# A change to a kernel

A Trainium2 kernel in Tile for eight cores. Each change is traced through the code before it is run; then its result is given, and at the end why.

## The inputs

From the reference program:

~~~python
kernel_name = 'mk_adaln_d1_jaxref_r4_ee8f5a'
_drawn_inputs = setup_float32
def setup_float32(seed: int=0):
    np.random.seed(seed)
    _w = jnp.asarray
    def _L0_attn_setup():
        import jax, jax.numpy as jnp
        import numpy as np
        DIM = 256
        HEADS = 16
        HEAD_DIM = DIM // HEADS
        SCALE = float(HEAD_DIM ** (-0.25))
        ROPE_BASE = 10000.0
        def apply_rope(x):
            B, N, H, D = x.shape
            half = D // 2
            inv_freq = 1.0 / ROPE_BASE ** (jnp.arange(half, dtype=jnp.float32) / half)
            freqs = jnp.arange(N, dtype=jnp.float32)[:, None] * inv_freq[None, :]
            cos = jnp.cos(freqs)[None, :, None, :].astype(x.dtype)
            sin = jnp.sin(freqs)[None, :, None, :].astype(x.dtype)
            x1, x2 = (x[..., :half], x[..., half:])
            return jnp.concatenate([x1 * cos - x2 * sin, x1 * sin + x2 * cos], axis=-1)
        key = jax.random.key(0)
        k1, k2, k3 = jax.random.split(key, 3)
        x = jax.random.normal(k1, (4, 1024, DIM), dtype=jnp.float32)
        w_qkv = jax.random.normal(k2, (DIM, 3 * DIM), dtype=jnp.float32) * 0.02
        w_out = jax.random.normal(k3, (DIM, DIM), dtype=jnp.float32) * 0.02
        return {'x': x, 'w_qkv': w_qkv, 'w_out': w_out}
    _L0_attn_in = _L0_attn_setup()
    def _L0_ffn_setup():
        import jax, jax.numpy as jnp
        import numpy as np
        B, S, D, H, E = (2, 512, 256, 1024, 8)
        key = jax.random.key(0)
        k0, k1, k2, k3 = jax.random.split(key, 4)
        x = jax.random.normal(k0, (B, S, D), dtype=jnp.float32)
        router_w = jax.random.normal(k1, (E, D), dtype=jnp.float32) * 0.02
        w1 = jax.random.normal(k2, (E, D, H), dtype=jnp.float32) * 0.02
        w2 = jax.random.normal(k3, (E, H, D), dtype=jnp.float32) * 0.02
        return {'x': x, 'router_w': router_w, 'w1': w1, 'w2': w2}
    _L0_ffn_in = _L0_ffn_setup()
    _L0_c = _w((lambda *s: np.random.randn(*s).astype(np.float32) * 0.05)(8, 256))
    _L0_wmod = _w((lambda *s: np.random.randn(*s).astype(np.float32) * 0.05)(256, 6 * 256) * 256 ** (-0.5))
    _d = {'L0_attn_x': _L0_attn_in['x'], 'L0_attn_w_qkv': _L0_attn_in['w_qkv'], 'L0_attn_w_out': _L0_attn_in['w_out'], 'L0_ffn_router_w': _L0_ffn_in['router_w'], 'L0_ffn_w1': _L0_ffn_in['w1'], 'L0_ffn_w2': _L0_ffn_in['w2'], 'L0_c': _L0_c, 'L0_wmod': _L0_wmod}
    _x0 = _d['L0_attn_x']
    _d['L0_attn_x'] = jax.random.normal(jax.random.fold_in(jax.random.key(0), 1), (8, 512, 256), dtype=_x0.dtype)
    del _x0
    return _d
def setup_float32(seed=0):
    import zlib
    import numpy as np
    out = dict(_drawn_inputs(seed))
    spreads = {}
    factors = {'L0_attn_w_qkv': 8.0,
     'L0_attn_w_out': 8.0,
     'L0_ffn_router_w': 3.299,
     'L0_ffn_w1': 2.946,
     'L0_ffn_w2': 2.867,
     'L0_c': 2.839,
     'L0_wmod': 2.832}
    for name, (base, spread) in spreads.items():
        noise = np.random.default_rng([zlib.crc32(name.encode()), seed]).standard_normal(out[name].shape)
        drawn = base * np.exp(spread * noise) if base else spread * noise
        out[name] = jnp.asarray(drawn.astype(out[name].dtype))
    for name, factor in factors.items():
        out[name] = (out[name] * factor).astype(out[name].dtype)
    return out
def setup_inputs():
    return {k: jnp.asarray(v).astype(jnp.bfloat16) for k, v in setup_float32(0).items()}
~~~

## The kernel

This version passes the check below. Parts that the changes do not touch are left out, as marked.

~~~python
import contextlib
import numpy as np
import concourse.bass as bass
import concourse.tile as tile
from concourse import mybir
from concourse.kernels.custom_comms.operand import get_peer_info
from concourse.libnrt import PhysicalAddress, logical_to_physical_core_id
F32 = mybir.dt.float32
I32 = mybir.dt.int32
U32 = mybir.dt.uint32
BF16 = mybir.dt.bfloat16
ALU = mybir.AluOpType
ACT = mybir.ActivationFunctionType
AX = mybir.AxisListType
P = 128
NT = 4
H = 16
E = 8
# ... lines 19 to 39 stand in the diff
def _consts():
    import ml_dtypes
    p = np.arange(P)
    cols = {}
    cols["ident"] = np.eye(P)
    cols["tri"] = (p[:, None] <= p[None, :]).astype(np.float32)
    cols["tris"] = (p[:, None] < p[None, :]).astype(np.float32)
    cols["ones"] = np.ones((P, P))
    cols["kident"] = -1000 * np.eye(P)
    cols["iota"] = np.broadcast_to(np.arange(CAP)[None, :], (P, CAP))
    bd = np.zeros((P, 8, 17))
    for h in range(8):
        bd[16 * h : 16 * h + 16, h, :] = 1
    cols["bd"] = bd.reshape(P, 136)
    inv = 1.0 / 10000.0 ** (np.arange(8, dtype=np.float32) / 8)
    fr = np.arange(512, dtype=np.float32)[:, None] * inv[None, :].astype(np.float32)
    co, si = 0.5 * np.cos(fr), 0.5 * np.sin(fr)
# ... lines 57 to 59 left out
    cols = {k: cols[k] for k in ("ident", "ones", "cos", "sin", "bd", "tri", "tris", "kident", "iota")}
# ... lines 61 to 79 left out
    return cb, off, cf, foff
def kernel(tc, ins, outs):
    nc = tc.nc
    x_d = ins["L0_attn_x"][0]
    c_d = ins["L0_c"]
    out_d = outs[0]
    cb_np, off, cf_np, foff = _consts()
    cb_d = nc.inline_tensor(cb_np, name="kconst_b")
# ... lines 88 to 94 stand in the diff
        xv = x_d.rearrange("(i p) d -> p i d", p=P)
        nc.sync.dma_start(out=xb[:, 0:2], in_=xv[:, 0:2])
        ccol = wp.tile([P, 2], BF16, name="ccol")
        nc.scalar.dma_start(out=ccol[:], in_=c_d[0, :].rearrange("(k p) -> p k", p=P))
        cb = wp.tile([P, cb_np.shape[1]], BF16, name="cb")
        nc.gpsimd.dma_start(out=cb[:, 0:256], in_=cb_d[:, 0:256])
        nc.sync.dma_start(out=xb[:, 2:4], in_=xv[:, 2:4])
        wm = fr.tile([P, 2, 1536], BF16, name="wm")
        wmv = ins["L0_wmod"].rearrange("(k p) n -> p k n", p=P)
        nc.sync.dma_start(out=wm[:, :, 0:512], in_=wmv[:, :, 0:512])
        wqkv = fr.tile([P, 2, 768], BF16, name="wqkv")
# ... lines 106 to 109 left out
        cf = wp.tile([P, cf_np.shape[1]], F32, name="cf")
        nc.gpsimd.dma_start(out=cf[:], in_=cf_d[:, :])
        nc.sync.dma_start(out=wm[:, :, 512:1536], in_=wmv[:, :, 512:1536])
        wo = fr.tile([P, 2, 256], BF16, name="wo")
        nc.sync.dma_start(out=wo[:], in_=ins["L0_attn_w_out"].rearrange("(k p) n -> p k n", p=P))
        rw = wp.tile([E, 256], BF16, name="rw")
        nc.sync.dma_start(out=rw[:], in_=ins["L0_ffn_router_w"][:, :])
        w1 = wp.tile([P, E, 2, 1024], BF16, name="w1")
        w2 = wp.tile([P, E, 8, 256], BF16, name="w2")
# ... lines 119 to 126 left out
        qT = fr.tile([P, 2, 512], BF16, name="qT")
        kE = fr.tile([P, 2, 512], BF16, name="kE")
        kO = fr.tile([P, 2, 512], BF16, name="kO")
        hT = fr.tile([P, 2, 512], BF16, name="hT")
        vx = [fr.tile([P, H, 17], BF16, name=f"vx{i}") for i in range(NT)]
        for i in range(NT):
            nc.gpsimd.memset(vx[i][:, :, 16:17], 1.0)
        eps = wp.tile([P, 1], F32, name="eps")
# ... lines 135 to 141 stand in the diff
        wog = fr.tile([P, 2, 256], BF16, name="wog")
        mv1 = fr.tile([P, NT, 2], F32, name="mv1")
        mv2 = fr.tile([P, NT, 2], F32, name="mv2")
        rs1 = fr.tile([P, NT], F32, name="rs1")
        rs2 = fr.tile([P, NT], F32, name="rs2")
        lg = wp.tile([P, NT, E], F32, name="lg")
        mx = wp.tile([P, NT, 8], F32, name="mx")
        m2 = wp.tile([P, NT, 8], F32, name="m2")
        mk = wp.tile([P, NT, E], F32, name="mk")
        sel = wp.tile([P, NT, E], BF16, name="sel")
        pc = wp.tile([P, NT, 2 * E], F32, name="pc")
        pos, cw = pc[:, :, 0:E], pc[:, :, E : 2 * E]
# ... lines 154 to 160 stand in the diff
        Pm = wp.tile([P, NT, E, CAP], BF16, name="Pm")
        tt = {}
# ... lines 163 to 175 stand in the diff
                return fn
            V, A, G, M = nc.vector, nc.scalar, nc.gpsimd, nc.tensor
            sil = wp.tile([P, 2], F32, name="sil")
            silh = wp.tile([P, 2], BF16, name="silh")
            sill = wp.tile([P, 2], F32, name="sill")
            en = wp.tile([P, 2], F32, name="en")
            silR = fr.tile([P, 2, 2, P], BF16, name="silR")
            @op
            def en0():
                A.activation(out=en[:], in_=ccol[:], func=ACT.Exp, scale=-1.0)
            @op
            def si1():
                V.tensor_scalar(en[:], en[:], 1.0, None, ALU.add)
            @op
            def si2():
                V.reciprocal(en[:], en[:])
            @op
            def si3():
                V.tensor_tensor(sil[:], en[:], ccol[:], ALU.mult)
            @op
            def si4():
                V.tensor_copy(silh[:], sil[:])
            @op
            def sl():
                V.tensor_tensor(sill[:], sil[:], silh[:], ALU.subtract)
            @op
            def sr():
# ... lines 203 to 205 left out
            def mod_mm(pair):
                t = pmm.tile([P, 4], F32, name="mc_ps", tag="mm")
                tt["mc", pair] = t
                for vi in range(2):
                    v = (0, 1, 3, 4)[2 * pair + vi]
                    for dh in range(2):
                        for k in range(2):
                            M.matmul(
                                t[:, 2 * vi + dh : 2 * vi + dh + 1],
                                lhsT=wm[:, k, v * 256 + dh * P : v * 256 + dh * P + P],
# ... lines 216 to 219 left out
            def mod_out(pair):
                t = tt["mc", pair]
                V.tensor_scalar(mcol[:, 2 * pair + 1], t[:, 2:4], 1.0, None, ALU.add)
                V.tensor_copy(mcol[:, 2 * pair], t[:, 0:2])
            for pair in range(2):
                ops[f"mc{pair}"] = lambda pair=pair: mod_mm(pair)
                ops[f"mo{pair}"] = lambda pair=pair: mod_out(pair)
            gab = fr.tile([P, 256], F32, name="gab")
            gs = fr.tile([P, 256], F32, name="gs")
            gc = wp.tile([P, 256], F32, name="gc")
            gs1 = wp.tile([P, 256], F32, name="gs1")
            gab1 = wp.tile([P, 256], F32, name="gab1")
            def gate_mm(gi, pool, tag):
# ... lines 233 to 235 left out
                for hl in range(2):
                    for k in range(2):
                        M.matmul(
# ... lines 239 to 246 left out
            def gp():
                gate_mm(0, pmm, "mm")
            @op
            def ga():
                A.activation(out=gab[:], in_=tt["g", 0][:], func=ACT.Abs, scale=2.0)
            @op
            def gsg():
                V.tensor_scalar(gs[:], tt["g", 0][:], 0.0, 0.5, ALU.is_ge, ALU.subtract)
            @op
            def gb():
                V.scalar_tensor_tensor(gB[:, 0], gab[:], 0.5, gs[:], ALU.max, ALU.mult)
            @op
            def gp1():
                gate_mm(1, pS, "S")
            @op
            def gc1():
                A.copy(gc[:], tt["g", 1][:])
                A.activation(out=gab1[:], in_=tt["g", 1][:], func=ACT.Abs, scale=2.0)
            def gate1():
                V.tensor_scalar(gs1[:], gc[:], 0.0, 0.5, ALU.is_ge, ALU.subtract)
                V.scalar_tensor_tensor(gB[:, 1], gab1[:], 0.5, gs1[:], ALU.max, ALU.mult)
            for k in range(2):
                ops[f"wo{k}"] = lambda k=k: G.tensor_tensor(wog[:, k], wo[:, k], gB[:, 0], ALU.mult)
            @op
            def rt():
                t = tt["r", 0] = ptr.tile([P, 2, E], BF16, name="r_ps", tag="tr")
                for k in range(2):
                    M.transpose(t[:, k, :], rw[:, k * P : k * P + P], C("ident")[0:E, 0:E])
            @op
            def rc():
                V.tensor_copy(rwT[:], tt["r", 0][:])
            @op
            def rsc():
                for k in range(2):
                    V.tensor_scalar(rwS[:, k], rwT[:, k], mcol[:, 3, k : k + 1], None, ALU.mult)
            @op
            def rb():
                t = tt["b", 0] = ptr.tile([1, 2, E], F32, name="b_ps", tag="tr")
# ... lines 285 to 291 stand in the diff
                V.tensor_copy(brow[:], tt["b", 0][:])
            @op
            def rb2():
                t = tt["b", 1] = ptr.tile([P, 2, E], F32, name="b2_ps", tag="tr")
                M.matmul(
                    t[:].rearrange("p a b -> p (a b)"),
                    lhsT=onesf[0:1, :],
                    rhs=brow[:].rearrange("p a b -> p (a b)"),
                    start=True,
                    stop=True,
# ... lines 302 to 308 stand in the diff
            def aggr(key, mv, i):
                V.bn_aggr(mv[:, i, :], tt["st" + key, i][:])
            def rstd1(key, mv, i):
                t = T("lnv" + key, [P, 1], F32, ("lnv" + key, i))
                A.activation(out=t[:], in_=mv[:, i, 1:2], func=ACT.Ln, bias=eps[:])
            def rstd2(key, rs, i):
                A.activation(out=rs[:, i : i + 1], in_=tt["lnv" + key, i][:], func=ACT.Exp, scale=-0.5)
            def tile_ops(i):
                tsl = slice(i * P, i * P + P)
                state = {"first": True, "left": 4}
                def zs():
                    stats("1", i, xb[:, i, :])
                def zm():
                    aggr("1", mv1, i)
                def zl():
                    rstd1("1", mv1, i)
                def zr():
                    rstd2("1", rs1, i)
                def z():
                    t = T("z1", [P, 256], BF16, ("z1", i))
                    V.tensor_scalar(t[:], xb[:, i, :], mv1[:, i, 0:1], rs1[:, i : i + 1], ALU.subtract, ALU.mult)
                def tp():
                    t = tt["tp", i] = ptr.tile([P, 2, P], BF16, name="t_ps", tag="tr")
                    for k in range(2):
                        M.transpose(t[:, k, :], tt["z1", i][:, k * P : k * P + P], C("ident"))
                def ha():
                    V.tensor_scalar(
                        hT[:, 0, tsl], tt["tp", i][:, 0, :], mcol[:, 1, 0:1], mcol[:, 0, 0:1], ALU.mult, ALU.add
                    )
                def haa():
                    A.activation(
                        out=hT[:, 0, tsl],
                        in_=tt["tp", i][:, 0, :],
# ... lines 342 to 345 left out
                def hbv():
                    V.tensor_scalar(
                        hT[:, 1, tsl], tt["tp", i][:, 1, :], mcol[:, 1, 1:2], mcol[:, 0, 1:2], ALU.mult, ALU.add
                    )
                def hb():
                    A.activation(
                        out=hT[:, 1, tsl],
                        in_=tt["tp", i][:, 1, :],
# ... lines 354 to 357 left out
                def qk():
                    t = tt["qk", i] = pmm.tile([P, 512], F32, name="qk_ps", tag="mm")
                    for k in range(2):
                        M.matmul(t[:], lhsT=hT[:, k, tsl], rhs=wqkv[:, k, 0:512], start=(k == 0), stop=(k == 1))
                def qkb():
                    t = T("qkb", [P, 32, 2, 8], BF16, ("qkb", i))
                    A.copy(t[:].rearrange("p a b c -> p (a b c)"), tt["qk", i][:])
                def v():
                    t = tt["v", i] = pmm.tile([P, 256], F32, name="v_ps", tag="mm")
                    for k in range(2):
                        M.matmul(t[:], lhsT=hT[:, k, tsl], rhs=wqkv[:, k, 512:768], start=(k == 0), stop=(k == 1))
                def vc():
                    A.copy(vx[i][:, :, 0:16], tt["v", i][:].rearrange("p (h d) -> p h d", d=16))
                def vcv():
                    V.tensor_copy(vx[i][:, :, 0:16], tt["v", i][:].rearrange("p (h d) -> p h d", d=16))
                def t1(V=V):
                    cosb = C("cos")[:, i * 16 : i * 16 + 16].unsqueeze(1).broadcast_to([P, 32, 16])
                    t = T("t1", [P, 32, 16], BF16, ("t1", i))
                    V.tensor_tensor(t[:], tt["qkb", i][:].rearrange("p a b c -> p a (b c)"), cosb, ALU.mult)
                def rot(hf, eng):
                    if ("t2", i) not in tt:
                        T("t2", [P, 32, 2, 8], BF16, ("t2", i))
                    sinb = C("sin")[:, i * 16 + 8 * hf : i * 16 + 8 * hf + 8].unsqueeze(1).broadcast_to([P, 32, 8])
                    eng.tensor_tensor(tt["t2", i][:, :, hf], tt["qkb", i][:, :, 1 - hf], sinb, ALU.mult)
                def ta():
                    rot(0, G)
                def tb():
                    rot(1, G)
                def tva():
                    rot(0, V)
                def tvb():
                    rot(1, V)
                def zz(V=V):
                    a = tt["t1", i][:].rearrange("p a b -> p (a b)")
                    V.tensor_tensor(a, a, tt["t2", i][:].rearrange("p a b c -> p (a b c)"), ALU.add)
                def ex():
                    t = T("ex", [P, 512], BF16, ("ex", i))
                    A.activation(out=t[:], in_=tt["t1", i][:].rearrange("p a b -> p (a b)"), func=ACT.Exp)
                def rl():
                    a = tt["t1", i][:].rearrange("p a b -> p (a b)")
                    V.tensor_scalar(tt["t2", i][:].rearrange("p a b c -> p (a b c)"), a, 0.0, None, ALU.max)
                def rla():
                    a = tt["t1", i][:].rearrange("p a b -> p (a b)")
                    A.activation(out=tt["t2", i][:].rearrange("p a b c -> p (a b c)"), in_=a, func=ACT.Relu)
                def em():
                    V.tensor_scalar(tt["ex", i][:], tt["ex", i][:], 1.0, None, ALU.min)
                def ph(V=V):
                    e = tt["ex", i]
                    V.tensor_tensor(e[:], e[:], tt["t2", i][:].rearrange("p a b c -> p (a b c)"), ALU.add)
                def st():
                    for half in range(2):
                        M.matmul(
                            st_ps[:, half, :],
                            lhsT=tt["ex", i][:, 256 + half * P : 256 + half * P + P],
# ... lines 412 to 414 left out
                            skip_group_check=True,
                        )
                def bd():
                    t = T("bd", [P, 2, 136], BF16, ("bd", i))
                    V.tensor_tensor(t[:], st_ps[:], C("bd").unsqueeze(1).broadcast_to([P, 2, 136]), ALU.mult)
                def kt():
                    t = tt["k", i] = ptr.tile([P, 2, P], BF16, name="k_ps", tag="tr")
                    for k in range(2):
                        M.transpose(t[:, k, :], tt["ex", i][:, 256 + k * P : 256 + k * P + P], C("ident"))
                def qt():
                    t = tt["q", i] = ptr.tile([P, 2, P], BF16, name="q_ps", tag="tr")
                    for k in range(2):
                        M.transpose(t[:, k, :], tt["ex", i][:, k * P : k * P + P], C("ident"))
                def qc():
                    A.copy(qT[:, :, tsl], tt["q", i][:])
                def qcv():
                    V.tensor_copy(qT[:, :, tsl], tt["q", i][:])
                def ke():
                    V.tensor_scalar(kE[:, :, tsl], tt["k", i][:], Fc("me"), None, ALU.mult)
                def ko():
                    V.tensor_scalar(kO[:, :, tsl], tt["k", i][:], Fc("mo"), None, ALU.mult)
                def kea():
                    A.activation(out=kE[:, :, tsl], in_=tt["k", i][:], func=ACT.Copy, scale=Fc("me"))
                def koa():
                    A.activation(out=kO[:, :, tsl], in_=tt["k", i][:], func=ACT.Copy, scale=Fc("mo"))
                def S(h):
                    for j in (2 * h, 2 * h + 1):
                        tt["S", i, j] = pS.tile([P, 4, P], F32, name="S", tag="S")
                    for idx in range(4):
                        half, par = idx // 2, idx % 2
                        for j in (2 * h, 2 * h + 1):
                            M.matmul(
                                tt["S", i, j][:, idx, :],
# ... lines 448 to 452 left out
                def mv_(j):
                    sm = tt["sm", i, j] = fs.tile([P, 4, P], BF16, name="sm", bufs=10)
                    V.tensor_tensor(
                        sm[:], tt["S", i, j][:], C("tri").unsqueeze(1).broadcast_to([P, 4, P]), ALU.mult
                    )
                def ma(j):
                    sm = tt["sm", i, j] = fs.tile([P, 4, P], BF16, name="sm", bufs=10)
                    A.copy(sm[:], tt["S", i, j][:])
                def mg(j):
                    sm = tt["sm", i, j]
                    G.affine_select(
# ... lines 464 to 471 left out
                def vi():
# ... lines 473 to 475 left out
                    for half in range(2):
                        M.matmul(
                            t[:, half * 8 : half * 8 + 8, :].rearrange("p a b -> p (a b)"),
                            lhsT=qT[:, half, tsl],
                            rhs=tt["bd", i - 1][:, half, :],
                            start=(half == 0),
                            stop=False,
                            skip_group_check=True,
                        )
                    state["first"] = False
                def av(j):
                    state["left"] -= 1
                    for idx in range(4):
                        half, par = idx // 2, idx % 2
                        h = half * 8 + 2 * j + par
                        M.matmul(
# ... lines 492 to 496 left out
                            skip_group_check=True,
                        )
                        state["first"] = False
                def dn():
                    t = T("dn", [P, H], F32, ("dn", i))
                    V.tensor_scalar(t[:], tt["o", i][:, :, 16], 1e-6, None, ALU.max)
                def dr():
                    t = tt["dn", i]
                    V.reciprocal(t[:], t[:])
                def ob():
                    o = T("ob", [P, 256], BF16, ("ob", i))
                    V.tensor_tensor(
                        o[:].rearrange("p (h d) -> p h d", d=16),
                        tt["o", i][:, :, 0:16],
                        tt["dn", i][:].unsqueeze(2).broadcast_to([P, H, 16]),
                        ALU.mult,
                    )
                def ot():
                    t = tt["ot", i] = ptr.tile([P, 2, P], BF16, name="ot_ps", tag="tr")
                    for k in range(2):
                        M.transpose(t[:, k, :], tt["ob", i][:, k * P : k * P + P], C("ident"))
                def oc():
                    t = T("oT", [P, 2, P], BF16, ("oT", i))
                    A.copy(t[:], tt["ot", i][:])
                def ocv():
                    t = T("oT", [P, 2, P], BF16, ("oT", i))
                    V.tensor_copy(t[:], tt["ot", i][:])
                def a():
                    t = tt["a", i] = pmm.tile([P, 256], F32, name="a_ps", tag="mm")
                    M.matmul(t[:], lhsT=C("ident"), rhs=xb[:, i, :], start=True, stop=False)
                    for k in range(2):
                        M.matmul(t[:], lhsT=tt["oT", i][:, k, :], rhs=wog[:, k, :], start=False, stop=(k == 1))
                def xc():
                    A.copy(x1[:, i, :], tt["a", i][:])
                def xcv():
                    V.tensor_copy(x1[:, i, :], tt["a", i][:])
                def xs():
                    stats("2", i, tt["a", i][:])
                def xm():
                    aggr("2", mv2, i)
                def xl():
                    rstd1("2", mv2, i)
                def xr():
                    rstd2("2", rs2, i)
# ... lines 541 to 550 stand in the diff
                def z2a():
                    A.activation(
                        out=z2b[:, i], in_=x1[:, i], func=ACT.Identity, scale=rs2[:, i : i + 1], bias=tt["nm", i][:]
                    )
                def zt():
                    t = tt["zt", i] = ptr.tile([P, 2, P], F32, name="zt_ps", tag="tr")
                    for dh in range(2):
                        dsl = slice(dh * P, dh * P + P)
                        M.matmul(t[:, dh], lhsT=xb[:, i, dsl], rhs=C("ident"), start=True, stop=False)
                        for k in range(2):
                            M.matmul(
                                t[:, dh], lhsT=wog[:, k, dsl], rhs=tt["oT", i][:, k, :], start=False, stop=(k == 1)
                            )
                def zc():
                    t = T("zT", [P, 2, P], F32, ("zT", i))
                    A.copy(t[:], tt["zt", i][:])
                def zcv():
                    t = T("zT", [P, 2, P], F32, ("zT", i))
                    V.tensor_copy(t[:], tt["zt", i][:])
                def l():
                    t = tt["l", i] = pmm.tile([P, E], F32, name="l_ps", tag="mm")
                    for k in range(2):
# ... lines 573 to 584 stand in the diff
                    )
                def ty():
                    V.tensor_copy(m2[:, i, 0:2], mx[:, i, 0:2])
                def tm():
                    V.match_replace(mk[:, i], m2[:, i], lg[:, i], 3.0e38)
                def ts():
                    V.tensor_scalar(sel[:, i], mk[:, i], 2.9e38, None, ALU.is_ge)
                def pp():
                    t = tt["pp", i] = pmm.tile([P, E], F32, name="pos_ps", tag="mm")
                    for j in range(i + 1):
                        M.matmul(
                            t[:],
                            lhsT=C("tris") if j == i else C("ones"),
                            rhs=sel[:, j],
                            start=(j == 0),
                            stop=False,
                        )
# ... lines 602 to 615 stand in the diff
                for h in range(2):
                    ops[f"S.{i}.{h}"] = lambda h=h: S(h)
                for j in range(4):
                    for n, fn in (("mv", mv_), ("ma", ma), ("mg", mg), ("av", av)):
# ... lines 620 to 630 stand in the diff
                        mybir.EngineType.PE,
                        mybir.EngineType.DVE,
                        mybir.EngineType.Activation,
                        mybir.EngineType.Pool,
                    }
                )
            )
            for name in ORDER.split():
                ops[name]()
        es.close()
        bp = es.enter_context(tc.sbuf_pool(name="bp", bufs=1, reuse_waits="tile"))
        posB = bp.tile([P, E, 512], BF16, name="posB")
        cwB = bp.tile([P, E, 512], BF16, name="cwB")
        posB2 = bp.tile([P, 4, 512], BF16, name="posB2")
        cwB2 = bp.tile([P, 4, 512], BF16, name="cwB2")
        mine = bp.tile([P, NT, 256], BF16, name="mine")
        every = [bp.tile([P, 7, 256], BF16, name=f"every{i}") for i in range(NT)]
        ysb = bp.tile([P, 12, 256], BF16, name="ysb")
        PT = bp.tile([P, 12, 512], BF16, name="PT")
        ss = wp.tile([P, NT], F32, name="ss")
        pcr = wp.tile([2 * E, 512], BF16, name="pcr")
# ... lines 652 to 681 stand in the diff
                for dh in range(2):
                    if dh == 1 and e == 0:
                        A.activation(
                            out=xe[:, dh],
                            in_=src[dh],
                            func=ACT.Identity,
                            scale=mcol[:, 3, dh : dh + 1],
                            bias=mcol[:, 2, dh : dh + 1],
                        )
                        continue
                    V.tensor_scalar(
                        xe[:, dh], src[dh], mcol[:, 3, dh : dh + 1], mcol[:, 2, dh : dh + 1], ALU.mult, ALU.add
                    )
            def up(e):
                ht = hts[e] = sp.tile([P, 8, CAP], BF16, name="ht", bufs=4)
                for mp in range(4):
                    h_ps = ph.tile([P, 2, CAP], F32, name="h_ps", tag="h_ps")
                    for mm in range(2):
                        m = mp * 2 + mm
                        for k in range(2):
                            M.matmul(
                                h_ps[:, mm],
                                lhsT=w1[:, e, k, m * P : m * P + P],
                                rhs=xes[e][:, k],
# ... lines 706 to 709 left out
            def down(e):
                y_ps = py.tile([P, 256], F32, name="y_ps", tag="y")
                for m in range(8):
                    M.matmul(y_ps[:], lhsT=hts[e][:, m, 0:P], rhs=w2[:, e, m], start=(m == 0), stop=(m == 7))
                V.tensor_tensor(ysb[:, e], y_ps[:], gB[:, 1], ALU.mult)
            def down_pair(g):
                y2_ps = py.tile([P, 256], F32, name="y2_ps", tag="y")
                for m in range(8):
                    for hf in range(2):
                        M.matmul(
                            y2_ps[64 * hf : 64 * hf + 64, :],
                            lhsT=hts[2 * g + hf][:, m, P:CAP],
# ... lines 722 to 725 left out
                V.tensor_tensor(ysb[:, 8 + g], y2_ps[:], gB[:, 1], ALU.mult)
            def place(s, X=V):
# ... lines 728 to 730 left out
                X.tensor_tensor(PT[:, s], eq[:], cbb, ALU.mult)
            def rows():
                t = py.tile([2 * E, 512], F32, name="row_ps", tag="y")
                for i in range(NT):
                    M.transpose(t[:, i * P : i * P + P], pc[:, i], Fc("identf"))
                A.copy(pcr[:], t[:])
                nc.sync.dma_start(out=pcd[:, :], in_=pcr[:])
            def spread():
                for k, (main, pair) in enumerate(((posB, posB2), (cwB, cwB2))):
                    nc.sync.dma_start(
                        out=main[:].rearrange("p e t -> p (e t)"),
                        in_=pcd[k * E : k * E + E, :].flatten().partition_broadcast(P),
                    )
                    pv = pcd[k * E : k * E + E, :].rearrange("(g two) t -> two g t", two=2)
                    for hf in range(2):
                        G.dma_start(out=pair[64 * hf : 64 * hf + 64], in_=pv[hf].partition_broadcast(64))
            cnt = wp.tile([P, E], F32, name="cnt")
            kf = wp.tile([P, E], F32, name="kf")
# ... lines 749 to 755 stand in the diff
                V.tensor_scalar(kf[:], cnt[:], float(CAP), None, ALU.is_gt)
                V.scalar_tensor_tensor(kf[:], cnt[:], float(CAP + P), kf[:], ALU.is_gt, ALU.add)
                V.scalar_tensor_tensor(kf[:], cnt[:], float(CAP + 2 * P), kf[:], ALU.is_gt, ALU.add)
                V.tensor_reduce(ks[:], kf[:], AX.X, ALU.add)
                V.tensor_copy(ki[:], ks[:])
            def overflow():
                trips = nc.values_load(ki[0:1, 0:1], min_val=0, max_val=24)
                with tc.If(trips > 0):
                    left = ov.tile([P, E], F32, name="left")
                    V.tensor_scalar(left[:], cnt[:], float(CAP), None, ALU.subtract)
                    posx = ov.tile([P, NT, E], F32, name="posx")
                    V.tensor_scalar(posx[:], pos, float(CAP), None, ALU.subtract)
# ... lines 768 to 774 left out
                    yo = ov.tile([P, 256], BF16, name="yo")
                    with tc.For_i(0, trips):
                        V.max(top[:], left[:])
                        V.max_index(idx[:], top[:], left[:])
                        e = nc.values_load(idx[0:1, 0:1], min_val=0, max_val=E - 1)
                        one = bass.ds(e, 1)
                        for i in range(NT):
                            V.tensor_scalar(G1[:, i], C("iota")[:, 0:P], posx[:, i, one], None, ALU.is_equal)
# ... lines 783 to 789 stand in the diff
                                    t[:, dh],
                                    lhsT=z2b[:, i, dh * P : dh * P + P],
                                    rhs=G1[:, i],
                                    start=(i == 0),
                                    stop=(i == NT - 1),
                                )
                        for dh in range(2):
                            V.tensor_scalar(
# ... lines 798 to 804 stand in the diff
                                    M.matmul(
                                        t[:, mm],
                                        lhsT=w1[:, one, k, m * P : m * P + P].rearrange("p a b -> p (a b)"),
                                        rhs=xo[:, k],
                                        start=(k == 0),
# ... lines 810 to 816 stand in the diff
                                lhsT=ho[:, m],
                                rhs=w2[:, one, m].rearrange("p a b -> p (a b)"),
                                start=(m == 0),
# ... lines 820 to 831 stand in the diff
                                    lhsT=GT[:, (2 * h + i) * P : (2 * h + i + 1) * P],
                                    rhs=yo[:],
                                    start=True,
                                    stop=True,
                                )
                            V.tensor_tensor(x1[:, 2 * h : 2 * h + 2], x1[:, 2 * h : 2 * h + 2], t[:], ALU.add)
# ... lines 838 to 844 stand in the diff
            up(0)
            V.tensor_tensor(cw, el[:], sel[:], ALU.mult)
            affine(1)
            V.tensor_reduce(ss[:], cw, AX.X, ALU.add)
            V.scalar_tensor_tensor(ss[:], zsum[:], 1e-9, ss[:], ALU.mult, ALU.add)
            V.reciprocal(ss[:], ss[:])
            V.tensor_tensor(cw, cw, ss[:].unsqueeze(2).broadcast_to([P, NT, E]), ALU.mult)
            build_p(2)
            up(1)
            gather(2)
# ... lines 855 to 859 left out
            for ev in every:
                G.memset(ev[:], 0.0)
            for s in (8, 1, 9, 10, 11):
                place(s, G)
            places = ([], [], [], [0, 2], [3], [4, 5], [6, 7], [])
            for e in range(E):
                down(e)
                if e + 3 < E:
                    gather(e + 3)
# ... lines 869 to 880 left out
                    overflow()
            for i in range(NT):
                acc = ph.tile([P, 256], F32, name="acc", tag="h_ps")
                slots = [0, 1, 2, 3, 4, 5, 6, 8, 9, 10, 7, 11]
                for s in slots:
                    M.matmul(
                        acc[:], lhsT=PT[:, s, i * P : i * P + P], rhs=ysb[:, s], start=(s == 0), stop=(s == 11)
# ... lines 888 to 893 stand in the diff
                first = arm.logical - rank
                pas = [
                    PhysicalAddress.from_phys(
                        logical_to_physical_core_id(first + r, arm.node_id_4, trn_type="TRN2"), node_id=arm.node_id_4
                    )
                    for r in range(8)
                ]
# ... lines 901 to 920 left out
        es.close()
~~~

## The check

Each version is built for the chip and then run in the instruction-level simulator with its race detector on. The run must end, and the outputs must be finite and agree with the reference within bounds. A version can fail by a data race, a semaphore race, a deadlock, NaN or inf, wrong values, a read of memory that it has not written, or a refusal by the build. The simulator fills memory that was never written with NaN and refuses most reads of bytes that still belong to an earlier tile. Tile gives a tile its slot at its first write; tiles of one tag take their slots in the order in which the code first writes them, while other ready work may be reordered; a deadlock over slots is found when the kernel is built. The race detector takes semaphore waits and drains, with what follows from them, as order. Queue order serves between TensorE's matmuls and transposes, except in the row-tile case below; on another engine it does not order a compute instruction's write after an earlier compute instruction's read, whatever the distance. It also counts as data races, when nothing orders them, two engines on one PSUM bank and 32-partition quadrant, reads included; two matmuls from different row tiles of one tiling mode into one bank and quadrant; and two Pool instructions in which different Q7 cores both read or both write the same 16 partitions, the cores being counted from each operand's start partition. A wait on an engine's compute instruction covers its earlier compute instructions. Most reads of SBUF or PSUM bytes last written under another tensor's name are refused, padding included.

## Change 1, to the kernel above

~~~diff
--- before.py
+++ after.py
@@ -19,21 +19,21 @@
 CAP = 192
 MESH = ("core_a", "core_b", "hbm")
 ORDER = """
-en0 si1 zs.0 si2 zm.0 si3 zl.0 si4 zs.2 zr.0 zm.2 z.0 mc0 zl.2 zs.3 tp.0 zr.2 mo0 zm.3 ha.0 zl.3 z.2 zr.3
-zs.1 hb.0 tp.2 zm.1 z.3 qk.0 zl.1 ha.2 hbv.2 zr.1 tp.3 z.1 qkb.0 qk.2 hbv.3 ha.3 ta.0 t1.0 tp.1 qk.3 qkb.2
-ha.1 sl tvb.0 hb.1 v.0 ta.2 tvb.2 zz.0 qkb.3 qk.1 vcv.0 ex.0 t1.2 t1g.3 v.3 tvb.3 qkb.1 em.0 v.2 rl.0 vc.3
-rt tvb.1 v.1 t1g.1 vc.2 tva.1 sr mc1 rc ph.0 mo1 kt.0 rsc st.0 zzg.2 qt.0 zz.1 koa.0 gp qcv.0 kea.0 rl.1
-bd.0 ex.1 ta.3 S.0.0 gsg ex.2 rb em.1 zzg.3 ph.1 ma.0.0 em.2 ma.0.1 kt.1 rr rl.2 qt.1 ke.1 mg.0.0 vc.1 S.0.1
-qcv.1 ex.3 ko.1 st.1 phg.2 vi.0 mv.0.2 av.0.0 ma.0.3 vi.1 rb2 ga em.3 rla.3 S.1.1 bd.1 mg.0.3 kt.2 rbc
-mv.1.3 ma.1.2 st.2 qt.2 mg.0.1 av.0.3 kea.2 av.0.2 ph.3 mg.1.2 S.1.0 qc.2 gb koa.2 av.1.3 av.0.1 mv.1.1
-ma.1.0 wo1 av.1.2 qt.3 kt.3 dn.0 qc.3 mg.1.0 S.2.0 dr.0 kea.3 ob.0 av.1.1 vi.2 ma.2.0 mv.2.1 wo0 av.1.0 ot.0
-koa.3 dn.1 mg.2.0 S.2.1 dr.1 oc.0 ob.1 av.2.1 a.0 ma.2.2 mv.2.3 ot.1 av.2.0 xs.0 mg.2.2 S.3.0 oc.1 xm.0
-av.2.3 xcv.0 zt.1 ma.3.1 mv.3.0 av.2.2 xl.0 zt.0 mg.3.1 xr.0 dn.2 dr.2 nm.0 S.3.1 ob.2 zc.0 a.1 c2.0 zcv.1
-ma.3.2 bd.2 l.0 ma.3.3 xs.1 mg.3.2 z2a.0 xcv.1 ot.2 mg.3.3 vi.3 lb.0 xm.1 av.3.0 oc.2 tx.0 av.3.1 ty.0 xl.1
-av.3.2 tm.0 av.3.3 ng.0 xr.1 a.2 ts.0 el.0 dn.3 nm.1 dr.3 pp.0 zt.2 ob.3 xc.2 ps.0 ot.3 xs.2 zc.2 l.1 oc.3
-xm.2 z2.1 xl.2 c2.1 pm.0.0 a.3 xr.2 lb.1 nm.2 tx.1 zt.3 z2a.2 xs.3 l.2 ng.1 ty.1 xm.3 zc.3 tm.1 xcv.3 xl.3
-ts.1 c2.2 xr.3 l.3 w w el.1 lb.2 nm.3 tx.2 z2a.3 ng.2 ty.2 c2.3 pp.1 w w w w tm.2 el.2 gp1 lb.3 ts.2 tx.3
-ps.1 ty.3 pp.2 w w w w w w tm.3 ng.3 gc1 ts.3 ps.2 pm.1.0 pp.3 pm.2.0 el.3 ps.3 pm.3.0
+en0 si1 zs.1 zs.0 zs.2 zm.0 zm.2 si2 zl.2 si3 si4 zm.1 zr.2 sl mc0 zl.1 z.2 zr.1 mo0 zl.0 tp.2 z.1 zr.0 sr
+hbv.2 tp.1 ha.2 hbv.1 qk.2 ha.1 z.0 zs.3 tp.0 qkb.2 qk.1 zm.3 ha.0 zl.3 tvb.2 ta.2 mc1 zr.3 t1.2 hb.0 v.1
+z.3 qkb.1 rt mo1 tp.3 zz.2 vc.1 qk.0 tb.1 hbv.3 ex.2 tva.1 ha.3 t1g.1 v.0 rl.2 qkb.0 em.2 qk.3 rc ph.2 vc.0
+t1.0 tb.0 kt.2 qkb.3 zz.1 qt.2 v.3 kea.2 ta.0 qcv.2 gp t1.3 ex.1 tvb.3 ta.3 zz.0 v.2 koa.2 em.1 ex.0 rl.1
+zzg.3 S.2.1 ph.1 ma.2.2 rl.0 kt.1 em.0 qt.1 rsc ma.2.3 mg.2.2 ke.1 qc.1 rl.3 S.2.0 ko.1 ga mg.2.3 ph.0 vc.2
+rb ma.2.0 mv.2.1 kt.0 vc.3 st.0 rr mg.2.0 gsg kea.0 S.1.1 bd.0 koa.0 rb2 mv.1.3 ma.1.2 st.1 qt.0 ex.3 vi.1
+bd.1 mg.1.2 S.1.0 gb qc.0 vi.2 em.3 av.2.0 ma.1.0 wo0 vi.0 av.2.2 ph.3 av.2.3 ma.1.1 av.2.1 rbc av.1.2 rsx
+mg.1.0 av.1.3 dn.2 qt.3 dr.2 S.0.0 ob.2 qc.3 mg.1.1 av.1.0 mv.0.1 ma.0.0 ot.2 wo1 kt.3 av.1.1 st.2 ocv.2
+koa.3 S.0.1 mg.0.0 dn.1 kea.3 dr.1 av.0.1 ob.1 zt.2 ma.0.3 mv.0.2 ot.1 a.2 zc.2 mg.0.3 bd.2 oc.1 S.3.1 xs.2
+av.0.3 av.0.0 mv.3.2 ma.3.3 av.0.2 zt.1 xc.2 dn.0 mg.3.3 S.3.0 dr.0 xm.2 ob.0 a.1 xl.2 ma.3.1 mv.3.0 ot.0
+xr.2 vi.3 xs.1 av.3.2 mg.3.1 oc.0 av.3.0 av.3.3 xm.1 a.0 zcv.1 xl.1 xcv.1 av.3.1 xr.1 zt.0 xs.0 z2g.1 dn.3
+xm.0 l.1 xc.0 dr.3 ob.3 zc.0 xl.0 z2.2 ot.3 xr.0 l.0 lb.1 z2g.0 oc.3 tx.1 ty.1 tm.1 a.3 ts.1 ng.1 lb.0 el.1
+tx.0 zt.3 xs.3 ng.0 el.0 l.2 xm.3 zcv.3 xl.3 ty.0 xr.3 tm.0 xc.3 l.3 ts.0 lb.2 z2g.3 tx.2 ty.2 tm.2 pp.0
+pp.1 w w w w gp1 lb.3 ps.1 ng.2 tx.3 ts.2 pmg.1.0 ty.3 el.2 ps.0 pp.2 ga.0 w w w w w tm.3 gc1 ts.3 ps.2 ng.3
+pp.3 ga.1 ga.2 pm.2.0 pmg.0.0 el.3 ps.3 pm.3.0
 """
 def input_shard_spec():
     return {"L0_attn_x": (MESH, None, None), "L0_c": (MESH, None)}
@@ -88,7 +88,7 @@
     cf_d = nc.inline_tensor(cf_np, name="kconst_f")
     pcd = nc.dram_tensor("pcd", [2 * E, 512], BF16)
     with tc.sbuf_pool(name="w", bufs=1) as wp, tc.sbuf_pool(name="s", bufs=2) as sp:
-        es, es2 = contextlib.ExitStack(), contextlib.ExitStack()
+        es, es2, es3 = contextlib.ExitStack(), contextlib.ExitStack(), contextlib.ExitStack()
         fr = es.enter_context(tc.sbuf_pool(name="fr", bufs=1))
         fs = es.enter_context(tc.sbuf_pool(name="fs", bufs=2))
         xb = fr.tile([P, NT, 256], BF16, name="xb")
@@ -135,7 +135,9 @@
         nc.vector.memset(eps[:], 1e-5)
         x1 = wp.tile([P, NT, 256], F32, name="x1")
         z2b = wp.tile([P, NT, 256], BF16, name="z2b")
-        onesf = fr.tile([P, P], F32, name="onesf")
+        mean_w = fr.tile([P, 1], F32, name="mean_w")
+        nc.gpsimd.memset(mean_w[:], 1.0 / 256)
+        onesf = fr.tile([1, P], F32, name="onesf")
         nc.gpsimd.memset(onesf[:], 1.0)
         mcol = wp.tile([P, 4, 2], F32, name="mcol")
         gB = wp.tile([P, 2, 256], F32, name="gB")
@@ -154,7 +156,7 @@
         nc.vector.memset(m2[:], -3.0e38)
         rwT = wp.tile([P, 2, E], F32, name="rwT")
         rwS = wp.tile([P, 2, E], F32, name="rwS")
-        rbias = wp.tile([P, 2, E], F32, name="rbias")
+        rbias = wp.tile([P, E], F32, name="rbias")
         neg = wp.tile([P, NT], F32, name="neg")
         el = wp.tile([P, NT, E], F32, name="el")
         zsum = wp.tile([P, NT], F32, name="zsum")
@@ -163,13 +165,31 @@
         def T(name, shape, dt, key):
             tt[key] = fr.tile(shape, dt, name=name + "_" + str(key[1]))
             return tt[key]
+        ptr = es3.enter_context(tc.psum_pool(name="ptr", bufs=2, reuse_waits="tile"))
+        pst = es3.enter_context(tc.psum_pool(name="pst", bufs=1, reuse_waits="tile"))
+        xes = {}
+        def gather(e, tiles=range(NT)):
+            if e not in xes:
+                t = ptr.tile([P, 2, CAP], F32, name="xe_ps", tag="tr")
+                xes[e] = [t[:, 0], t[:, 1]]
+                if e == 0:
+                    u = pst.tile([P, CAP], F32, name="xe0_ps", tag="x")
+                    xes[e][1] = u[:]
+            for i in tiles:
+                for dh in range(2):
+                    nc.tensor.matmul(
+                        xes[e][dh],
+                        lhsT=z2b[:, i, dh * P : dh * P + P],
+                        rhs=Pm[:, i, e],
+                        start=(i == 0 and (dh == 0 or e == 0)),
+                        stop=(i == NT - 1),
+                        skip_group_check=True,
+                    )
         with (
             tc.psum_pool(name="pmm", bufs=3) as pmm,
-            tc.psum_pool(name="ptr", bufs=2) as ptr,
             tc.psum_pool(name="pS", bufs=2) as pS,
-            tc.psum_pool(name="pst", bufs=1) as pst,
         ):
-            st_ps = pst.tile([P, 2, 136], F32, name="st_ps")
+            st_ps = pst.tile([P, 2, 136], F32, name="st_ps", tag="x")
             ops = {}
             def op(fn):
                 ops[fn.__name__] = fn
@@ -285,7 +305,7 @@
                 for k in range(2):
                     M.matmul(t[:, 0], lhsT=mcol[:, 2, k : k + 1], rhs=rwT[:, k], start=(k == 0), stop=(k == 1))
                 for k in range(2):
-                    M.matmul(t[:, 1], lhsT=onesf[:, 0:1], rhs=rwS[:, k], start=(k == 0), stop=(k == 1))
+                    M.matmul(t[:, 1], lhsT=mean_w[:], rhs=rwS[:, k], start=(k == 0), stop=(k == 1))
             brow = fr.tile([1, 2, E], F32, name="brow")
             @op
             def rr():
@@ -302,7 +322,10 @@
                 )
             @op
             def rbc():
-                V.tensor_copy(rbias[:], tt["b", 1][:])
+                V.tensor_copy(rbias[:], tt["b", 1][:, 0])
+            @op
+            def rsx():
+                V.tensor_tensor(rwS[:], rwS[:], tt["b", 1][:, 1:2].broadcast_to([P, 2, E]), ALU.subtract)
             def stats(key, i, src):
                 t = T("bst" + key, [P, 6], F32, ("st" + key, i))
                 V.bn_stats(t[:], src)
@@ -541,10 +564,7 @@
                 def nm():
                     t = T("nm", [P, 1], F32, ("nm", i))
                     V.tensor_scalar(t[:], mv2[:, i, 0:1], rs2[:, i : i + 1], -1.0, ALU.mult, ALU.mult)
-                def c2():
-                    t = T("c2", [P, E], F32, ("c2", i))
-                    V.scalar_tensor_tensor(t[:], rbias[:, 1], tt["nm", i][:], rbias[:, 0], ALU.mult, ALU.add)
-                def z2():
+                def z2(V=V):
                     V.tensor_scalar(
                         z2b[:, i], x1[:, i], mv2[:, i, 0:1], rs2[:, i : i + 1], ALU.subtract, ALU.mult
                     )
@@ -573,12 +593,12 @@
                         M.matmul(t[:], lhsT=tt["zT", i][:, k], rhs=rwS[:, k], start=(k == 0), stop=(k == 1))
                 def lb():
                     V.scalar_tensor_tensor(
-                        lg[:, i], tt["l", i][:], rs2[:, i : i + 1], tt["c2", i][:], ALU.mult, ALU.add
+                        lg[:, i], tt["l", i][:], rs2[:, i : i + 1], rbias[:], ALU.mult, ALU.add
                     )
                 def tx():
                     V.max(mx[:, i], lg[:, i])
                 def ng():
-                    V.tensor_scalar(neg[:, i : i + 1], mx[:, i, 0:1], -1.0, None, ALU.mult)
+                    G.tensor_scalar(neg[:, i : i + 1], mx[:, i, 0:1], -1.0, None, ALU.mult)
                 def el_():
                     A.activation(
                         out=el[:, i], in_=lg[:, i], func=ACT.Exp, bias=neg[:, i : i + 1], accum_out=zsum[:, i : i + 1]
@@ -602,14 +622,14 @@
                     M.matmul(t[:], lhsT=C("kident"), rhs=sel[:, i], start=False, stop=True)
                 def ps():
                     V.tensor_scalar(pos[:, i], tt["pp", i][:], 1000.0, None, ALU.add)
-                def pm(e):
+                def pm(e, V=V):
                     V.tensor_scalar(Pm[:, i, e, :], C("iota"), pos[:, i, e : e + 1], None, ALU.is_equal)
                 one = dict(
                     zs=zs, zm=zm, zl=zl, zr=zr, z=z, tp=tp, ha=ha, haa=haa, hb=hb, hbv=hbv, qk=qk, qkb=qkb, v=v, vc=vc, vcv=vcv, rla=rla, ocv=ocv, zcv=zcv,
                     t1=t1, ta=ta, tb=tb, tva=tva, tvb=tvb, zz=zz, ex=ex, rl=rl, em=em, ph=ph, st=st, bd=bd, kt=kt, qt=qt,
                     qc=qc, qcv=qcv, ke=ke, kea=kea, ko=ko, koa=koa, vi=vi, dn=dn, dr=dr, ob=ob, ot=ot, oc=oc, a=a, xc=xc, xcv=xcv,
-                    xs=xs, xm=xm, xl=xl, xr=xr, z2=z2, nm=nm, c2=c2, zt=zt, zc=zc, l=l, lb=lb, tx=tx, ty=ty, tm=tm, ts=ts,
-                    pp=pp, ps=ps, z2a=z2a, t1g=lambda: t1(G), zzg=lambda: zz(G), phg=lambda: ph(G), ng=ng, el=el_,
+                    xs=xs, xm=xm, xl=xl, xr=xr, z2=z2, nm=nm, zt=zt, zc=zc, l=l, lb=lb, tx=tx, ty=ty, tm=tm, ts=ts,
+                    pp=pp, ps=ps, z2a=z2a, z2g=lambda: z2(G), t1g=lambda: t1(G), zzg=lambda: zz(G), phg=lambda: ph(G), ng=ng, el=el_,
                 )
                 for n, fn in one.items():
                     ops[f"{n}.{i}"] = fn
@@ -620,11 +640,14 @@
                         ops[f"{n}.{i}.{j}"] = lambda fn=fn, j=j: fn(j)
                 for e in range(2):
                     ops[f"pm.{i}.{e}"] = lambda e=e: pm(e)
+                    ops[f"pmg.{i}.{e}"] = lambda e=e: pm(e, G)
             for i in range(NT):
                 tile_ops(i)
             def wm_():
                 M.matmul(st_ps[:, 0, 0:P], lhsT=C("ident"), rhs=C("ones"), start=True, stop=True)
             ops["w"] = wm_
+            for i in range(NT - 1):
+                ops[f"ga.{i}"] = lambda i=i: gather(0, [i])
             es2.enter_context(
                 tc.manual_schedule(
                     engines={
@@ -652,30 +675,12 @@
         with (
             tc.psum_pool(name="py", bufs=2, reuse_waits="tile") as py,
             tc.psum_pool(name="ph", bufs=3, reuse_waits="tile") as ph,
-            tc.psum_pool(name="pg", bufs=2, reuse_waits="tile") as pg,
-            tc.psum_pool(name="px", bufs=1, reuse_waits="tile") as px,
             tc.sbuf_pool(name="ov", bufs=1, reuse_waits="tile") as ov,
         ):
-            xes, hts = {}, {}
+            hts = {}
             def build_p(e):
                 for i in range(NT):
                     V.tensor_scalar(Pm[:, i, e, :], C("iota"), pos[:, i, e : e + 1], None, ALU.is_equal)
-            def gather(e):
-                t = pg.tile([P, 2, CAP], F32, name="xe_ps")
-                xes[e] = [t[:, 0], t[:, 1]]
-                if e == 0:
-                    u = px.tile([P, CAP], F32, name="xe0_ps", tag="x")
-                    xes[e][1] = u[:]
-                for i in range(NT):
-                    for dh in range(2):
-                        M.matmul(
-                            xes[e][dh],
-                            lhsT=z2b[:, i, dh * P : dh * P + P],
-                            rhs=Pm[:, i, e],
-                            start=(i == 0 and (dh == 0 or e == 0)),
-                            stop=(i == NT - 1),
-                            skip_group_check=True,
-                        )
             def affine(e):
                 src = xes[e]
                 xe = xes[e] = sp.tile([P, 2, CAP], BF16, name="xe", bufs=3)
@@ -749,7 +754,7 @@
             ks = wp.tile([P, 1], F32, name="ks")
             ki = wp.tile([P, 1], I32, name="ki")
             def count_overflow():
-                t = px.tile([P, E], F32, name="cnt_ps", tag="x")
+                t = pst.tile([P, E], F32, name="cnt_ps", tag="x")
                 for i in range(NT):
                     M.matmul(t[:], lhsT=C("ones"), rhs=sel[:, i], start=(i == 0), stop=(i == NT - 1))
                 V.tensor_copy(cnt[:], t[:])
@@ -783,7 +788,7 @@
                             V.tensor_scalar(
                                 G2[:, i], C("iota")[:, 0:P], posx[:, i, one], cw[:, i, one], ALU.is_equal, ALU.mult
                             )
-                        t = px.tile([P, 2, P], F32, name="xo_ps", tag="x")
+                        t = pst.tile([P, 2, P], F32, name="xo_ps", tag="x")
                         for dh in range(2):
                             for i in range(NT):
                                 M.matmul(
@@ -798,7 +803,7 @@
                                 xo[:, dh], t[:, dh], mcol[:, 3, dh : dh + 1], mcol[:, 2, dh : dh + 1], ALU.mult, ALU.add
                             )
                         for mp in range(4):
-                            t = px.tile([P, 2, P], F32, name="ho_ps", tag="x")
+                            t = pst.tile([P, 2, P], F32, name="ho_ps", tag="x")
                             for mm in range(2):
                                 m = mp * 2 + mm
                                 for k in range(2):
@@ -810,7 +815,7 @@
                                         stop=(k == 1),
                                     )
                             A.activation(out=ho[:, 2 * mp : 2 * mp + 2], in_=t[:], func=ACT.Gelu)
-                        t = px.tile([P, 256], F32, name="yo_ps", tag="x")
+                        t = pst.tile([P, 256], F32, name="yo_ps", tag="x")
                         for m in range(8):
                             M.matmul(
                                 t[:],
@@ -820,12 +825,12 @@
                                 stop=(m == 7),
                             )
                         V.tensor_tensor(yo[:], t[:], gB[:, 1], ALU.mult)
-                        t = px.tile([P, 512], F32, name="gt_ps", tag="x")
+                        t = pst.tile([P, 512], F32, name="gt_ps", tag="x")
                         for i in range(NT):
                             M.transpose(t[:, i * P : i * P + P], G2[:, i], Fc("identf"))
                         V.tensor_copy(GT[:], t[:])
                         for h in range(2):
-                            t = px.tile([P, 2, 256], F32, name="ao_ps", tag="x")
+                            t = pst.tile([P, 2, 256], F32, name="ao_ps", tag="x")
                             for i in range(2):
                                 M.matmul(
                                     t[:, i],
@@ -838,7 +843,7 @@
                         V.tensor_scalar(posx[:, :, one], posx[:, :, one], float(P), None, ALU.subtract)
                         V.tensor_scalar(left[:, one], left[:, one], float(P), None, ALU.subtract)
             A.preload_act_table_set("gelu_and_others")
-            gather(0)
+            gather(0, [NT - 1])
             build_p(1)
             affine(0)
             gather(1)
@@ -888,6 +893,7 @@
                     )
                 V.tensor_tensor(mine[:, i], acc[:], x1[:, i], ALU.add)
         es2.close()
+        es3.close()
         with tc.collective(replica_groups=[list(range(8))], shared_outs=[ev[:] for ev in every], sems=NT) as cc:
             for arm in tc.SwitchCoreId(engines=[mybir.EngineType.Pool]):
                 rank = arm.logical % 8
~~~

### Trace

1. The hunks in order.
   - ORDER is rewritten. It gains `ga.0`–`ga.2`, `pmg.*`, `z2g.*` and `rsx`, and drops `c2.*`.
   - `es3` is added. It holds pools `ptr` (2 bufs, tag "tr") and `pst` (1 buf, tag "x").
   - `mean_w` [P,1] is added, `onesf` shrinks to [1,P], and `rbias` shrinks to [P,E].
   - `gather(e, tiles)` moves ahead of the scheduled part. It writes `xe_ps` (tag "tr") and, for e=0, `xe0_ps` (tag "x").
   - `st_ps` gets tag "x".
   - `rb` uses `mean_w`, `rbc` copies half 0, and the new `rsx` subtracts from `rwS`.
   - `c2` goes, `z2` takes an engine, and `lb` adds `rbias`.
   - `ng` moves to Pool, and `pm` takes an engine.
   - Pools `pg` and `px` go. The tail uses `ptr` and `pst`.
   - Of `gather(0)`, only `gather(0, [NT - 1])` remains in the tail, and `es3.close()` is added.

2. PSUM banks. In the first part `pmm` 3 + `pS` 2 + `ptr` 2 + `pst` 1 = 8. In the tail `py` 2 + `ph` 3 + `ptr` 2 + `pst` 1 = 8. `xe_ps` is 2·192·4 = 1536 bytes, `st_ps` is 2·136·4 = 1088, and `gt_ps` is 2048. Each fits one bank, so the space is sufficient.

3. Router algebra. `mean_w` is 1/256, so `t[:, 1]` becomes the mean over the 256 rows of `rwS`. `rb2` broadcasts it through `onesf[0:1, :]`, which the [1,P] tile still covers. `rsx` computes `rwS` minus that mean. Then x·(w − mean w) equals (x − mean x)·w, so the dropped `c2` term with `nm` is accounted for. ORDER has `rb`, `rr`, `rb2`, `rbc`, `rsx`, and only later `l.1`, so each `l` reads the centred weights. This holds.

4. New operands. `rsx` has one PSUM input and an SBUF output on VectorE, which is allowed. `ng`, `z2g` and `pmg` run on Pool with `mx`, `neg`, `x1`, `z2b`, `pos` and `Pm`, all in SBUF. The Trainium skill's PSUM page bars GpSimd from PSUM, and none of these is there. `mean_w` is written by a Pool memset before `rb`.

5. Attention order. `st.0`, `bd.0`, `st.1`, `bd.1`, `st.2`, `bd.2` appear in that sequence, so each `bd` reads the prefix it needs. `S.2.1` comes after `qcv.2`, `kea.2` and `koa.2`. `vi.2` comes after `bd.1` and `qc.0`, and it reads `bd.1` and `qT` tile 2. These producers are in place.

6. Tag "tr". After `ga.0` takes one slot with `xe_ps`, does any later op in ORDER need "tr"? What follows is `w`, `tm.3`, `gc1`, `ts.3`, `ps.2`, `ng.3`, `pp.3`, `ga.1`, `ga.2`, `pm.2.0`, `pmg.0.0`, `el.3`, `ps.3`, `pm.3.0`. None is a "tr" user: `pp` uses "mm". In the tail `gather(1)` takes the other slot, and `gather(2)` comes after `affine(0)` has read the first. This tag has no cycle.

7. Tag "x", one slot. `st_ps = pst.tile([P, 2, 136], F32, name="st_ps", tag="x")` takes it at its first write, `st.0` (the first `w` comes later). Then `ga.0` runs `u = pst.tile([P, CAP], F32, name="xe0_ps", tag="x")` and writes `xes[0][1]` with the matmul for dh=1, i=0. The slot must first be released by `st_ps`, and the release depends on every accessor of `st_ps`.

8. Who accesses `st_ps` last? `wm_` is `M.matmul(st_ps[:, 0, 0:P], ...)`. ORDER reads `pp.1 w w w w gp1 ... pp.2 ga.0 w w w w w tm.3`. Four `w` come before `ga.0`, and five come after it. The five later ones write `st_ps`, so its release waits for them.

9. Can those five run before `ga.0`? The ops are traced inside `tc.manual_schedule` with `mybir.EngineType.PE` among its engines, so the TensorE order is the written one. `ga.0` on PE waits for the slot, the slot waits for the fifth later `w`, and that `w` stands behind `ga.0` on PE. This is a closed cycle. In the version before, `st_ps` had a pool of its own and `xe0_ps` took `px` after the scheduled part, so the trailing `w` ops met no competitor.

10. Does `reuse_waits="tile"` on `pst` open the cycle? It concerns waits on reuse of the space. It gives no second slot, since `bufs=1`, and it does not remove the later accesses to `st_ps`. The cycle stays.

11. The other gather inputs. `ga.0` reads `rhs=Pm[:, i, e]` with i=0, e=0. Its only writer in ORDER is `pmg.0.0`, on the last line, after `ga.0`, and there is no `pm.0.0`. `ga.2` reads `Pm[:, 2, 0]`, yet `pm.2.0` stands directly after it. `ga.1` is served by `pmg.1.0`. So even if the slot cycle did not exist, the first gather would read bytes of `Pm` that no printed line has written, with NaN filled in. This is a second fault, met only when the program is run.

12. Pool closing. `es3.close()` comes after `es2.close()`, and the last `pst` and `ptr` users are in the tail before it. Nothing further arises there.

13. Weighing. Two faults stand: the single "x" slot demanded by `xe0_ps` while `st_ps` still has five later writes on the same fixed queue, and the reads of `Pm` ahead of their writers. The first depends on no timing and is found when the kernel is built. The second needs a run. The forecast is a deadlock over slots at the build. The main doubt is whether the fixed order could let the `w` ops pass `ga.0`, in which case the unwritten read would come first.

Verdict before the run: it deadlocks (chance of passing: 4 in 100).

### Result

The version deadlocked.

~~~text
concourse.bass_interp.DeadlockException: Deadlock detected!
Tile xe0_ps_831 (needed by I-833, InstMatmult from kernel.py::180) is waiting for a slot of tag 'x' of pool 'pst' (bufs=1); all of that tag's slots are held by st_ps_198.
If the tiles on a line above must be live at the same time, raise bufs= for their tag or give some of them another tag.
Core 0, ins I-834, InstMatmult from kernel.py::647 deadlocked waiting for instruction I-833, InstMatmult from kernel.py::180 to start in instruction I-834
Core 0, ins I-835, InstMatmult from kernel.py::647 deadlocked waiting for instruction I-834, InstMatmult from kernel.py::647 to start in instruction I-835
Core 0, ins I-836, InstMatmult from kernel.py::647 deadlocked waiting for instruction I-835, InstMatmult from kernel.py::647 to start in instruction I-836
Core 0, ins I-846, InstMatmult from kernel.py::615 deadlocked waiting for instruction I-838, InstMatmult from kernel.py::647 to start in instruction I-846
Core 0, ins I-847, InstMatmult from kernel.py::615 deadlocked waiting for instruction I-846, InstMatmult from kernel.py::615 to start in instruction I-847
Core 0, ins I-848, InstMatmult from kernel.py::615 deadlocked waiting for instruction I-847, InstMatmult from kernel.py::615 to start in instruction I-848
Core 0, ins I-850, InstMatmult from kernel.py::622 deadlocked waiting for instruction I-849, InstMatmult from kernels/tile_own_9
~~~

## Trying a fix

Steps 7 to 9 found this: I-833 is the dh=1 matmul of `ga.0`, first write of `xe0_ps_831`; `st_ps_198` holds tag 'x'; I-834 to I-838 are the later `w`. Step 11's unwritten `Pm` reads need mending too. The message is cut.

~~~diff
--- before.py
+++ after.py
@@ -33,6 +33,6 @@
 xm.0 l.1 xc.0 dr.3 ob.3 zc.0 xl.0 z2.2 ot.3 xr.0 l.0 lb.1 z2g.0 oc.3 tx.1 ty.1 tm.1 a.3 ts.1 ng.1 lb.0 el.1
 tx.0 zt.3 xs.3 ng.0 el.0 l.2 xm.3 zcv.3 xl.3 ty.0 xr.3 tm.0 xc.3 l.3 ts.0 lb.2 z2g.3 tx.2 ty.2 tm.2 pp.0
-pp.1 w w w w gp1 lb.3 ps.1 ng.2 tx.3 ts.2 pmg.1.0 ty.3 el.2 ps.0 pp.2 ga.0 w w w w w tm.3 gc1 ts.3 ps.2 ng.3
-pp.3 ga.1 ga.2 pm.2.0 pmg.0.0 el.3 ps.3 pm.3.0
+pp.1 w w w w gp1 lb.3 ps.1 ng.2 tx.3 ts.2 pmg.1.0 ty.3 el.2 ps.0 pp.2 w w w w w tm.3 gc1 ts.3 ps.2 ng.3
+pmg.0.0 pp.3 ga.0 ga.1 pm.2.0 ga.2 el.3 ps.3 pm.3.0
 """
 def input_shard_spec():
~~~

All nine `w` and `bd.2` now precede `ga.0`, so `st_ps` can release the one "x" slot. `pmg.0.0` precedes `ga.0`, `pmg.1.0` precedes `ga.1`, and `pm.2.0` precedes `ga.2`; tile 3 is gathered in the tail after `pm.3.0`. The tile order 0 to 3 keeps the start flags right, and the bank total stays 8. What remains is a fault in the tail or in a left-out line that the deadlock hid. Chance of passing: 87 in 100.

The patched version passed the check.

The run confirms that the order builds and gives right values; the patched version was not run on a chip. The patch cures both faults. That it builds shows the slot cycle gone; that the reads of `Pm` also needed mending was not tested on its own. It gives up the early place of `ga.0`, now behind the five `w` and `pp.3`. Dropping those five `w` would also free the slot while `ga.0` stayed ahead of `pp.3`.

## Why change 1 failed

The deciding rule is that Tile releases a tile's slot only after all of that tile's accesses, and the message names the holder of the only slot of tag 'x'. In the kernel before change 1, which also had `w` ops, `st_ps` had `pst` to itself and `xe0_ps` used `px`.

The second rule is that a matmul traced ahead of its operand's writer is not made to wait for that writer. Before the change `gather(0)` stood in the tail, behind the `pm` ops.

On a chip. The build stops while the instructions are being ordered, so no program exists and nothing reaches a chip.

The trace in hindsight. The forecast was right, by the right cause. Steps 7 to 9 decided it. The result settles the doubt in step 13 whether the `w` ops could pass `ga.0`: they could not. It also confirms step 10.

Step 11's second fault, `ga.0` ahead of `pmg.0.0` and `ga.2` ahead of `pm.2.0`, never came to a run, because the build stopped first. It rests on the printed ORDER. The patched version does not have it: `pmg.0.0` precedes `ga.0`, `pmg.1.0` precedes `ga.1`, `pm.2.0` precedes `ga.2`, and `pm.3.0` precedes `gather(0, [NT - 1])` in the tail.

To carry over. When a change makes tiles share the slots of one tag and moves one tile's first write into a hand-ordered schedule, find every later access to the tiles that hold the slots, warm-up matmuls included. If each of those tiles has an access that must wait for that first write, through the engine's order or a chain of waits, no slot can ever change hands. Then check that each moved read still stands behind the writers of its operands.
